# A change to a kernel

A Trainium2 kernel in raw Bass. Each change is traced through the code before it is run; then its result is given, and at the end why.

## The inputs

From the reference program:

~~~python
kernel_name = 'mk_flamingo_gated_d1_seqx_r4_c2dca7'
~~~

The reference program's inputs, by name, type and shape:

~~~text
x: float32 [32, 256, 256]
ctx_768: float32 [32, 77, 192]
g_xattn: float32 [1]
g_ffn: float32 [1]
L0_xattn_Wq: float32 [256, 512]
L0_xattn_Wk: float32 [192, 512]
L0_xattn_Wv: float32 [192, 512]
L0_xattn_Wout: float32 [512, 256]
L0_xattn_bout: float32 [256]
L0_ffn_Wg: float32 [16, 256]
L0_ffn_W1: float32 [16, 256, 256]
L0_ffn_W2: float32 [16, 128, 256]
L0_ffn_Ws1: float32 [256, 512]
L0_ffn_Ws2: float32 [256, 256]
~~~

## The kernel

This version passes the check below. Parts that the changes do not touch are left out, as marked.

~~~python
from contextlib import ExitStack
from itertools import islice
import concourse.bass as bass
from concourse import mybir
ALU = mybir.AluOpType
ACT = mybir.ActivationFunctionType
AX = mybir.AxisListType
F32 = mybir.dt.float32
F32R = mybir.dt.float32r
BF16 = mybir.dt.bfloat16
I32 = mybir.dt.int32
P = 128
B, N, D = 32, 256, 256
# ... lines 14 to 16 left out
E, HID = 16, 128
HS = 2 * HID
T = B * N
TILES = T // P
DC = D // P
GB = 4
GROUPS = B // GB
GK = GB * CK
# ... lines 25 to 27 left out
SLOT_TILES = TILES + E
# ... lines 29 to 34 left out
SLOT_ROWS = E // 2 * REGION
ROWS = SLOT_ROWS + P
LN_EPS = 1e-5
SCALE = DH ** -0.5
MPAR = DC * GB * HK
KP = 96
def wait(eng, sem, value):
    if not isinstance(value, int) or value > 0:
        eng.wait_ge(sem, value)
# ... lines 44 to 57 left out
def allocator(nc, ctx):
    def sb(name, shape, dt=F32):
        return ctx.enter_context(nc.sbuf_tensor(name, shape, dt))
    def ps(name, shape):
        return ctx.enter_context(nc.psum_tensor(name, shape, F32))
# ... lines 63 to 98 stand in the diff
    link(g.tensor_tensor(var, stats[:, :, 2], stats[:, :, 5], ALU.add))
    link(g.tensor_scalar(var, var, 1.0 / D, None, ALU.mult))
    link(g.tensor_tensor(var, var, work, ALU.add))
    link(g.tensor_scalar(rstd.bitcast(I32), var.bitcast(I32), -0.5, float(SEED), ALU.mult, ALU.add))
    link(g.tensor_scalar(var, var, -0.5, None, ALU.mult))
    for _ in range(3):
        link(g.tensor_tensor(work, rstd, rstd, ALU.mult))
# ... lines 106 to 111 stand in the diff
    a.ctx_raw = sb("ctx_raw", [P, 2, GK])
    a.ctxM = [sb("ctxM_hi", [P, 2, GK], F32R), sb("ctxM_lo", [P, GK], F32R)]
    a.kT = [sb(f"kT_{s}", [P, GK], F32R) for s in ("hi", "lo")]
# ... lines 115 to 120 left out
    a.stats1 = sb("stats1", [P, TILES * 6])
    a.M = [sb(f"M_{s}", [P, 2 * MPAR], F32R) for s in ("hi", "lo")]
    a.PT = [sb(f"PT_{s}", [KP, H, N], F32R) for s in ("hi", "lo")]
    a.V = [sb(f"V_{s}", [KP, 4, 4, DH], F32R) for s in ("hi", "lo")]
# ... lines 125 to 136 left out
def load_group(sp, c, a, g):
    sp.dma_start(a.ctx_raw[:, 0, :], c.ctxT[0:P, bass.ds(g * GK, GK)]).then_inc(a.ctx_in, 16)
    for first in (0, CD - P):
        sp.dma_start(a.ctx_raw[first:first + CD - P, 1, :], c.ctxT[P:CD, bass.ds(g * GK, GK)]).then_inc(a.ctx_in, 16)
def load_x_side(sp, c, a, b, par):
    sp.dma_start(a.xT_raw[par][:, :, :],
                 c.xT[:, bass.ds(b * N, N)].rearrange("(c p) n -> p c n", p=P)).then_inc(a.xT_in[par], 16)
    sp.dma_start(a.ctxb_raw[par][:, 0, :], c.ctxT[0:P, bass.ds(b * CK, CK)]).then_inc(a.ctxb_in[par], 16)
    for first in (0, CD - P):
        sp.dma_start(a.ctxb_raw[par][first:first + CD - P, 1, :], c.ctxT[P:CD, bass.ds(b * CK, CK)]
                     ).then_inc(a.ctxb_in[par], 16)
def load_x(sp, c, a, b, par):
    sp.dma_start(a.x_tok[par][:, :, :], c.x[bass.ds(b * N, N), :].rearrange("(i p) d -> p i d", p=P)
                 ).then_inc(a.x_in[par], 16)
def load_x_ahead(sp, c, a, b, par):
    sp.dma_start(a.x_ahead[par][:, :, :], c.x[bass.ds((b + 2 * GB) * N, N), :].rearrange("(i p) d -> p i d", p=P)
# ... lines 153 to 155 left out
def low(nc, lo, hi, source, done):
    nc.vector.tensor_tensor(lo, source, f32(hi), ALU.subtract).then_inc(done, 1)
# ... lines 158 to 161 left out
def split_group(nc, pool, a, g):
    pool.wait_ge(a.ctx_hi, g + 1)
    nc.gpsimd.tensor_tensor(a.ctxM[1][:, :], a.ctx_raw[:, 0, :], f32(a.ctxM[0][:, 0, :]),
                            ALU.subtract).then_inc(a.ctx_first, 1)
    pool.wait_ge(a.ctx_first, g + 1)
    nc.gpsimd.tensor_tensor(a.ctxM[0][CD - P:P, 1, :], a.ctx_raw[CD - P:P, 1, :],
                            f32(a.ctxM[0][CD - P:P, 1, :]), ALU.subtract).then_inc(a.ctx_split, 1)
# ... lines 169 to 174 left out
def split_batch(nc, pool, a, b, par):
    pool.wait_ge(a.x_hi, 2 * b + 2)
    nc.gpsimd.tensor_tensor(a.xT[par][1][:, :, :], a.xT_raw[par][:, :, :], f32(a.xT[par][0][:, :, :]),
                            ALU.subtract).then_inc(a.x_split, 1)
    nc.gpsimd.tensor_tensor(a.ctxb[par][1][:, :], a.ctxb_raw[par][:, 0, :],
                            f32(a.ctxb[par][0][:, 0, :]), ALU.subtract).then_inc(a.cb_first, 1)
    pool.wait_ge(a.cb_first, b + 1)
    nc.gpsimd.tensor_tensor(a.ctxb[par][0][CD - P:P, 1, :], a.ctxb_raw[par][CD - P:P, 1, :],
                            f32(a.ctxb[par][0][CD - P:P, 1, :]), ALU.subtract).then_inc(a.cb_split, 1)
# ... lines 184 to 207 left out
def M_out(a, s, parity, cc, h):
    region = a.M[s][:, bass.ds(parity * MPAR + cc * GB * HK, GB * HK)]
    return region.rearrange("p (b x) -> p b x", b=GB)[:, :, h * CK:(h + 1) * CK]
def M_bank(a, cc):
    return a.ps_proj[cc][:, 0:GK].rearrange("p (b k) -> p b k", b=GB)
# ... lines 213 to 219 left out
def busy(nc, c, bank, operand, count):
    for _ in range(count):
        nc.tensor.matmul(bank[:, 0:operand.shape[1]], c.ident[:, :], operand, start=True, stop=True)
def prepare(nc, c, a):
    XB = 2
    FIRST = 4 * GB
    with ExitStack() as ctx:
        sb, ps, sem = allocator(nc, ctx)
# ... lines 228 to 235 left out
        stats = a.stats1[:, :].rearrange("p (t s) -> p t s", s=6)
# ... lines 237 to 244 left out
        zeroed, w_hi, ident_done = sem("zeroed"), sem("w_hi"), sem("ident_done")
        def by_batch(bank):
# ... lines 247 to 253 stand in the diff
                    sp.dma_start(xs[n % XB][:, :, :], c.x[n * 512:(n + 1) * 512, :].rearrange("(i p) d -> p i d", p=P)
                                 ).then_inc(x_in[n % XB], 16)
# ... lines 256 to 263 left out
                sp.dma_start(c.bias[:, :], c.bout.broadcast_to((P, D))).then_inc(gates_in, 16)
# ... lines 265 to 280 left out
            @block.gpsimd
            def _(pool):
# ... lines 283 to 285 left out
                nc.gpsimd.tensor_tensor(c.wk_lo[:, :, :], wk_raw[:, :, :], f32(c.wk_hi[:, :, :]),
                                        ALU.subtract).then_inc(wk_lo_done, 1)
# ... lines 288 to 298 left out
                nc.gpsimd.tensor_tensor(c.wv_lo[:, :, :], wv_raw[:, :, :], f32(c.wv_hi[:, :, :]), ALU.subtract)
# ... lines 300 to 328 left out
            def _(act):
# ... lines 330 to 337 left out
                nc.scalar.activation(c.tanh_g[:, :], gates[:, :], ACT.Tanh).then_inc(tanh_done, 1)
# ... lines 339 to 362 left out
            def _(v):
                v.wait_ge(wq_in, 16)
                nc.vector.tensor_reduce(qmean[:, :], wq_raw[:, :, :], AX.X, ALU.add).then_inc(qmean_done, 1)
                v.wait_ge(qmean_done, 1)
                nc.vector.tensor_scalar(qmean[:, :], qmean[:, :], 1.0 / D, None, ALU.mult).then_inc(qmean_scaled, 1)
                v.wait_ge(qmean_scaled, 1)
                for q in range(4):
                    nc.vector.tensor_scalar(wq_raw[:, q, :], wq_raw[:, q, :], qmean[:, q:q + 1], SCALE,
                                            ALU.subtract, ALU.mult).then_inc(centred, 1)
# ... lines 372 to 374 left out
                def tile_stats(tiles):
                    for t in tiles:
# ... lines 377 to 379 left out
                        nc.vector.bn_stats(stats[:, t, :], source).then_inc(stats_done, 1)
# ... lines 381 to 396 left out
                nc.vector.tensor_scalar(c.bias[:, :], c.bias[:, :], c.tanh_g[:, 0:1], None, ALU.mult)
# ... lines 398 to 400 left out
                nc.vector.tensor_scalar(wo_raw[:, :, :], wo_raw[:, :, :], c.tanh_g[:, 0:1], None,
                                        ALU.mult).then_inc(wo_scaled, 1)
# ... lines 403 to 407 left out
def attend(nc, c, a):
    with ExitStack() as ctx:
        sb, ps, sem = allocator(nc, ctx)
        ctxb, xT, x_tok, M, PT, V = a.ctxb, a.xT, a.x_tok, a.M, a.PT, a.V
# ... lines 412 to 416 left out
        var1, work1 = sb("var1", [P, 4 * GB]), sb("work1", [P, 4 * GB])
        ps_proj = a.ps_proj
# ... lines 419 to 425 stand in the diff
        V_hi, PT_hi, OT_hi, exp_done = sem("V_hi"), sem("PT_hi"), sem("OT_hi"), sem("exp_done")
        V_lo, PT_lo, OT_lo = sem("V_lo"), sem("PT_lo"), sem("OT_lo")
# ... lines 428 to 433 stand in the diff
            for g in range(GROUPS):
                body(g, g == 0, g == GROUPS - 1)
        def exists(g):
# ... lines 437 to 443 stand in the diff
                    sp.wait_ge(x1_done, 2 * b + 2)
                    sp.dma_start(c.x1[bass.ds(b * N, N), :].rearrange("(i p) d -> p i d", p=P),
                                 x1_tok[par][:, :, :]).then_inc(x1_out[par], 16)
                def blank_rows(dram):
                    sp.dma_start(dram[SLOT_ROWS:ROWS, :], c.blank[:, :]).then_inc(c.blanked, 16)
                def body(g, first, last):
                    for q in range(GB):
                        b, par, nxt = GB * g + q, q % 2, (q + 1) % 2
# ... lines 452 to 457 left out
                        if not (last and q >= GB - 2):
# ... lines 459 to 461 left out
                        if not (last and q == GB - 1):
# ... lines 463 to 466 left out
                groups(sp, body)
                sp.wait_ge(c.blank_made, 3)
# ... lines 469 to 477 stand in the diff
                    pool.wait_ge(inv_done, 2 * b + i + 1)
                    pr = prob[i][:, :].rearrange("p (h k) -> p h k", h=H)
                    nc.gpsimd.tensor_tensor(pr, pr, row_sum[i][:, :].unsqueeze(2).broadcast_to((P, H, CK)),
# ... lines 481 to 488 stand in the diff
                        b, par, nxt = GB * g + q, q % 2, (q + 1) % 2
                        if not (last and q == GB - 1):
                            split_batch(nc, pool, a, b + 1, nxt)
                        norm(b, 0)
                        if q == GB - 1 and exists(g + 2):
# ... lines 494 to 496 left out
                        nc.gpsimd.tensor_tensor(xr, xr, c.bias[:, :].unsqueeze(1).broadcast_to((P, 2, D)),
                                                ALU.add).then_inc(biased, 1)
                        norm(b, 1)
# ... lines 500 to 505 stand in the diff
            def _(pe):
                def scores(b, g, q, i):
# ... lines 508 to 592 left out
            def _(act):
                def exponentials(b, i):
                    act.wait_ge(sub_done, 2 * b + i + 1)
                    nc.scalar.activation(prob[i][:, :], prob[i][:, :], ACT.Exp,
                                         scale=c.rstd1[:, bass.ds(2 * b + i, 1)]).then_inc(exp_done, 1)
# ... lines 598 to 635 left out
            def _(v):
                S = ps_s[:, :, 0:HALF].rearrange("p a (h k) -> p a h k", h=4)
                def subtract_max(b, i):
# ... lines 639 to 643 left out
                    nc.vector.tensor_tensor(prob[i][:, :].rearrange("p (a h k) -> p a h k", a=2, h=4), S,
                                            mx.unsqueeze(3).broadcast_to((P, 2, 4, CK)),
                                            ALU.subtract).then_inc(sub_done, 1)
                def sums(b, i):
                    v.wait_ge(exp_done, 2 * b + i + 1)
                    wait(v, normed, 2 * b + i - 1)
                    nc.vector.tensor_reduce(row_sum[i][:, :], prob[i][:, :].rearrange("p (h k) -> p h k", h=H),
                                            AX.X, ALU.add).then_inc(sum_done, 1)
                    v.wait_ge(sum_done, 2 * b + i + 1)
                    nc.vector.reciprocal(row_sum[i][:, :], row_sum[i][:, :]).then_inc(inv_done, 1)
# ... lines 654 to 656 left out
                def residual(b, b_half, par):
                    v.wait_ge(biased, b + 1)
                    wait(v, x1_out[par], 16 * b_half)
                    for i in range(2):
                        v.wait_ge(out_done, 2 * b + i + 1)
                        nc.vector.tensor_tensor(x1_tok[par][:, i, :], ps_o[i][:, 0:D], x_tok[par][:, i, :],
                                                ALU.add).then_inc(x1_done, 1)
                        v.wait_ge(x1_done, 2 * b + i + 1)
                        nc.vector.bn_stats(c.stats2[:, bass.ds((2 * b + i) * 6, 6)],
                                           x1_tok[par][:, i, :]).then_inc(x1_stats, 1)
                def low_M_units(b, g, q, head):
                    for k in (2 * head, 2 * head + 1):
                        low_M(nc, v, a, b + GB, (g + 1) % 2, q, k)
# ... lines 670 to 673 left out
                def stats_ahead(b, b_half, par, i):
                    v.wait_ge(a.ahead_in[par], 16 * (b_half + 1))
                    nc.vector.bn_stats(a.stats1[:, bass.ds((2 * (b + 2 * GB) + i) * 6, 6)],
                                       a.x_ahead[par][:, i, :]).then_inc(ahead_stats, 1)
                def body(g, first, last):
                    for q in range(GB):
                        b = GB * g + q
# ... lines 681 to 698 left out
                        if makes_K(g, q):
                            low_K(nc, v, a, b + GB + 1)
# ... lines 701 to 704 left out
                low_OT(B - 1, 0)
                low_OT(B - 1, 1)
                residual(B - 1, B // 2 - 1, (B - 1) % 2)
                v.wait_ge(x1_stats, 2 * B)
def mix(nc, c):
    STEPS = TILES // 4
    NX = 5
    NW = 2
# ... lines 713 to 720 stand in the diff
        row = [sb(f"row{i}", [P, 4, ROW]) for i in range(NX)]
        spare = row[NX - 1][:, :, :].rearrange("p i d -> p (i d)")
# ... lines 723 to 728 left out
        after, ones = sb("after", [P, P], BF16), sb("ones", [P, P], BF16)
        keep, tile_start = sb("keep", [P, 4 * E]), sb("tile_start", [P, 1])
        start, reached, sign = sb("start", [P, K2]), sb("reached", [P, K2]), sb("sign", [P, K2])
        tokens = sb("tokens", [P, TILES], I32)
        logits, rest = sb("logits", [P, 4, E]), sb("rest", [P, 4, E])
        equal, order = sb("equal", [P, 4 * E]), sb("order", [P, 4 * E])
        top = [sb(f"top{k}", [P, 4]) for k in range(CHOICES)]
        mask = [sb(f"mask{i}", [P, 4, CHOICES, E], BF16) for i in range(2)]
        signed = [sb(f"signed{i}", [P, 4, CHOICES, E], BF16) for i in range(2)]
        gap, half, over = (sb(name, [P, 4, E + 1]) for name in ("gap", "half", "over"))
        total = sb("total", [P, 4])
        spot = sb("spot", [P, 4, K2])
        slot1 = sb("slot1", [P, TILES], I32)
        padded_i, padded, ends = sb("padded_i", [P, K2], I32), sb("padded", [P, K2]), sb("ends", [P, K2])
        zeros, passed = sb("zeros_e", [P, E]), sb("passed", [P, K2])
# ... lines 744 to 746 left out
        ps_h = [ps(f"ps_ch{i}", [P, 512]) for i in range(3)]
        ps_o = [ps(f"ps_co{i}", [P, 2, D]) for i in range(2)]
        ps_r = ps("ps_r", [P, 512])
        ps_l = ps_r[:, 0:4 * 2 * E].rearrange("p (t e) -> p t e", t=4)
        ps_before, ps_count = ps_r[:, 256:256 + 4 * K2], ps_r[:, 384:384 + K2]
        ps_table = ps_r[0:1, 0:2 * CHOICES * SLOT_TILES]
        x1_in = [sem(f"cx_in{i}") for i in range(NX)]
        scattered = [sem(f"scattered{i}") for i in range(NX)]
# ... lines 755 to 761 stand in the diff
        g_done, u_done, silu_done, a_done = sem("g_done"), sem("u_done"), sem("csilu_done"), sem("ca_done")
        aT_hi, aT_lo, o_done, added = sem("caT_hi"), sem("caT_lo"), sem("co_done"), sem("added")
# ... lines 764 to 770 stand in the diff
            return t[:, :].unsqueeze(2).broadcast_to((P, 4, n))
        def by_choice(t):
# ... lines 773 to 779 stand in the diff
                    wait(sp, w_lo, e - NW + 1)
                    at, raw = raw_in[e % NW], w_raw[e % NW]
# ... lines 782 to 792 left out
                sp.dma_start(ws2_raw, c.Ws2.rearrange("(k p) h -> p k h", p=P)).then_inc(ws_in, 16)
                load_rows(1)
# ... lines 795 to 800 stand in the diff
                for G in range(STEPS):
                    if NX <= G + 3 < STEPS:
# ... lines 803 to 808 stand in the diff
            def _(pool):
                g = nc.gpsimd
                exact = dict(allow_small_or_imprecise_dtypes=True)
                steps = [0]
                def link(ins):
                    steps[0] += 1
                    ins.then_inc(consts, 1)
                    pool.wait_ge(consts, steps[0])
# ... lines 817 to 822 left out
                for regions in (start, reached):
                    link(g.iota(regions[:, :].rearrange("p (k e o) -> p k e o", k=CHOICES, o=2),
                                [[0, CHOICES], [REGION, E // 2], [REGION - 1, 2]], base=0, channel_multiplier=0,
# ... lines 826 to 828 left out
                link(g.iota(tokens[:, :], [[P, TILES]], base=0, channel_multiplier=1))
                pool.wait_ge(ws_hi, 1)
                g.tensor_tensor(ws1[1][:, :, :], ws1_raw, f32(ws1[0][:, :, :]), ALU.subtract).then_inc(ws_lo, 1)
                pool.wait_ge(ws_hi, 2)
                g.tensor_tensor(ws2[1][:, :, :], ws2_raw, f32(ws2[0][:, :, :]), ALU.subtract).then_inc(ws_lo, 1)
# ... lines 834 to 838 left out
                def low_weights(e):
                    pool.wait_ge(w_hi, e + 1)
                    wait(pool, aT_lo, 2 * e)
                    g.tensor_tensor(c.w_split[:, e, 1, :], w_raw[e % NW][:, :], f32(c.w_split[:, e, 0, :]),
                                    ALU.subtract).then_inc(w_lo, 1)
                def scatter(G):
                    pool.wait_ge(noted, G + 1)
                    for i in range(4):
# ... lines 847 to 849 left out
                        pool.indirect_dma_start(c.rows1, bass.IndirectOffsetOnAxis(slot1[:, t:t + 1], 0),
                                                row[G % NX][:, i, :], None).then_inc(scattered[G % NX], 16)
                for G in range(STEPS + 1):
                    if G < STEPS:
                        note(G)
                        low_weights(G)
                    if G >= 1:
                        scatter(G - 1)
                for u in range(NX):
                    pool.wait_ge(scattered[u], 64 * len(range(u, STEPS, NX)))
            @block.tensor
            def _(pe):
                def transpose_y(G):
                    pe.wait_ge(y_ready, G + 1)
                    wait(pe, yT_lo, 2 * G)
# ... lines 865 to 869 left out
                def score(G):
# ... lines 871 to 873 left out
                    for i in range(4):
                        token, out = slice(i * P, (i + 1) * P), ps_l[:, i, :]
                        for k in range(DC):
                            nc.tensor.matmul(out, hi[:, k, token], wg[:, k, :], start=k == 0, stop=False)
                            last = nc.tensor.matmul(out[:, 0:E], lo[:, k, token], wg[:, k, 0:E], start=False,
                                                    stop=k == DC - 1)
                    last.then_inc(l_done, 1)
                def hidden(G, n):
                    r = G % 2
                    for half_, first, done in ((0, HS + n * P, g_done), (1, n * P, u_done)):
# ... lines 884 to 887 left out
                        products(nc, ps_h[j % 3][:, :], [
# ... lines 889 to 901 left out
                def down(G):
                    p = G % 2
                    pe.wait_ge(aT_lo, 2 * G + 2)
                    for b in range(2):
                        wait(pe, added, 2 * (G - 1) + b + 1)
                        for i in (2 * b, 2 * b + 1):
                            last = products(nc, ps_o[b][:, i % 2, :], [
# ... lines 909 to 915 stand in the diff
                pe.wait_ge(ws_lo, 2)
                pe.wait_ge(consts, 9)
# ... lines 918 to 932 left out
                for n, column in enumerate((1, 0, 3, 2)):
                    last = nc.tensor.matmul(ps_table[:, n * SLOT_TILES:(n + 1) * SLOT_TILES],
# ... lines 935 to 941 stand in the diff
                    wait(act, u_done, 2 * (G - 1))
                    wait(act, l_done, G - 1)
# ... lines 944 to 946 left out
                def silu(G, n):
# ... lines 948 to 950 left out
                    nc.scalar.activation(a[n][:, :], ps_h[j % 3][:, :], ACT.Silu).then_inc(silu_done, 1)
# ... lines 952 to 958 left out
                def halves(G):
                    act.wait_ge(gap_ready, 2 * G + 2)
# ... lines 961 to 976 stand in the diff
                high_yT(0)
                nc.scalar.activation(ws2_raw, ws2_raw, ACT.Identity, scale=c.tanh_g[:, 1:2]).then_inc(ws_scaled, 1)
# ... lines 979 to 992 left out
            @block.vector
            def _(v):
                V = nc.vector
                steps = [0]
                def link(ins):
                    steps[0] += 1
                    ins.then_inc(chain, 1)
                    v.wait_ge(chain, steps[0])
                def low_yT(G):
                    for k in range(DC):
                        v.wait_ge(yT_hi, 2 * G + k + 1)
                        V.tensor_tensor(yT[G % 2][1][:, k, :], ps_y[k][:, :], f32(yT[G % 2][0][:, k, :]),
                                        ALU.subtract).then_inc(yT_lo, 1)
                def choose(G):
                    v.wait_ge(l_done, G + 1)
                    at = ps_l
                    link(V.tensor_copy(logits[:, :, :], at[:, :, 0:E]))
                    link(V.tensor_tensor(logits[:, :, :], at[:, :, E:], logits[:, :, :], ALU.add))
                    source = logits
                    for k in range(CHOICES):
                        link(V.tensor_reduce(top[k][:, :], source[:, :, :], AX.X, ALU.max))
                        link(V.tensor_tensor(by_tile(equal), source[:, :, :], per_tile(top[k], E), ALU.is_equal))
                        link(V.tensor_tensor_scan(order[:, :], keep[:, :], equal[:, :], 0.0, ALU.mult, ALU.add))
                        chosen = V.scalar_tensor_tensor(mask[G % 2][:, :, k, :], by_tile(order), 1.0, by_tile(equal),
                                                        ALU.is_equal, ALU.mult)
                        if k == 0:
                            link(chosen)
                            link(V.scalar_tensor_tensor(rest[:, :, :], mask[G % 2][:, :, 0, :], -3e38, logits[:, :, :],
                                                        ALU.mult, ALU.add))
# ... lines 1022 to 1024 left out
                    V.tensor_tensor(signed[G % 2][:, :, :, :].rearrange("p t k e -> p t (k e)"),
                                    mask[G % 2][:, :, :, :].rearrange("p t k e -> p t (k e)"),
                                    sign[:, :].unsqueeze(1).broadcast_to((P, 4, K2)), ALU.mult).then_inc(masked, 1)
                def gaps(G):
                    V.tensor_tensor(gap[:, :, 0:E], logits[:, :, :], per_tile(top[0], E), ALU.subtract
                                    ).then_inc(gap_ready, 1)
                    V.tensor_tensor(gap[:, :, E], top[1][:, :], top[0][:, :], ALU.subtract).then_inc(gap_ready, 1)
# ... lines 1032 to 1041 left out
                def place(G):
                    wait(v, scattered[G % NX], 64 * (G // NX))
                    v.wait_ge(ranked, G + 1)
                    before = ps_before.rearrange("p (t x) -> p t x", t=4)
                    link(V.tensor_tensor(spot[:, :, :], before, reached[:, :].unsqueeze(1).broadcast_to((P, 4, K2)),
                                         ALU.add))
                    V.tensor_tensor(reached[:, :], ps_count, reached[:, :], ALU.add).then_inc(counted, 1)
                    v.wait_ge(counted, G + 1)
                    link(V.tensor_tensor(spot[:, :, :], spot[:, :, :],
                                         mask[G % 2][:, :, :, :].rearrange("p t k e -> p t (k e)"), ALU.mult))
                    with nc.allow_low_precision(reason="one whole number, the other terms are zero"):
                        V.tensor_reduce(tail_of(G)[:, :, 1].bitcast(I32), spot[:, :, 0:E], AX.X, ALU.add
                                        ).then_inc(placed, 1)
                        V.tensor_reduce(slot1[:, 4 * G:4 * G + 4], spot[:, :, E:], AX.X, ALU.add
                                        ).then_inc(placed, 1)
                def low_aT(G, n):
                    v.wait_ge(aT_hi, 2 * G + n + 1)
                    V.tensor_tensor(aT[G % 2][1][:, n, :], a[n][:, :], f32(aT[G % 2][0][:, n, :]),
                                    ALU.subtract).then_inc(aT_lo, 1)
                def multiply(G, n):
# ... lines 1062 to 1064 left out
                    V.tensor_tensor(a[n][:, :], ps_h[j % 3][:, :], a[n][:, :], ALU.mult).then_inc(a_done, 1)
                def add_x1(G):
                    for b in range(2):
                        v.wait_ge(o_done, 2 * G + b + 1)
                        base = row[G % NX][:, 2 * b:2 * b + 2, 0:D]
                        V.tensor_tensor(base, ps_o[b][:, :, :], base, ALU.add).then_inc(added, 1)
                def tails():
                    link(V.tensor_scalar(back[:, :], sign[:, :], (P - 1) / 2, -(P - 1) / 2, ALU.mult, ALU.add))
                    V.tensor_tensor(c.tails[:, :], reached[0:1, :], back[0:1, :], ALU.add).then_inc(tails_ready, 1)
                def tables():
                    link(V.tensor_tensor(padded[:, :], reached[:, :], start[:, :], ALU.subtract))
                    link(V.tensor_tensor(padded[:, :], padded[:, :], sign[:, :], ALU.mult))
                    link(V.tensor_scalar(padded_i[:, :], padded[:, :], float(P - 1), None, ALU.add))
# ... lines 1078 to 1080 left out
                    for k in range(CHOICES):
                        mine = slice(k * E, (k + 1) * E)
                        link(V.tensor_tensor_scan(ends[:, mine], padded[:, mine], zeros[:, :], 0.0, ALU.add, ALU.add))
                    link(V.tensor_scalar(passed[:, :], ends[:, :], tile_start[:, 0:1], None, ALU.is_le))
                    link(V.tensor_reduce(table[:, 0:CHOICES], by_choice(passed), AX.X, ALU.add))
                    link(V.tensor_scalar(table[:, 0:CHOICES], table[:, 0:CHOICES], float(E - 1), float(WROW), ALU.min,
                                         ALU.mult))
                    link(V.scalar_tensor_tensor(at_row[:, :], padded[:, :], tile_start[:, 0:1], ends[:, :], ALU.add,
                                                ALU.subtract))
                    link(V.scalar_tensor_tensor(current[:, :], at_row[:, :], 0.0, passed[:, :], ALU.is_ge,
                                                ALU.subtract))
                    link(V.tensor_tensor(at_row[:, :], at_row[:, :], sign[:, :], ALU.mult))
                    link(V.tensor_tensor(at_row[:, :], at_row[:, :], start[:, :], ALU.add))
                    link(V.tensor_tensor(at_row[:, :], at_row[:, :], back[:, :], ALU.add))
                    link(V.tensor_tensor(at_row[:, :], at_row[:, :], current[:, :], ALU.mult))
                    link(V.tensor_reduce(table[:, CHOICES:], by_choice(at_row), AX.X, ALU.add))
# ... lines 1097 to 1105 stand in the diff
                low_yT(0)
                choose(0)
                gaps(0)
                for G in range(STEPS):
# ... lines 1110 to 1115 stand in the diff
                        low_aT(G - 1, 1)
                    if G + 1 < STEPS:
                        low_yT(G + 1)
# ... lines 1119 to 1130 left out
                v.wait_ge(consts, 11)
# ... lines 1132 to 1136 left out
def blank_tails(nc, eng, queue, c, dram, choice, experts, done):
    for first in experts[::4]:
        with ExitStack() as registers:
            held = [registers.enter_context(eng.register(f"tail_{choice}_{first + i}")) for i in range(4)]
            eng.load(held, c.tails[0:1, choice * E + first:choice * E + first + 4])
            for register in held:
                at = eng.snap(register, donate=True, min_val=0, max_val=SLOT_ROWS - P)
                queue.dma_start(dram[bass.ds(at, P), :], c.blank[:, :]).then_inc(done, 16)
def passes(nc, c):
# ... lines 1146 to 1148 left out
    with ExitStack() as ctx:
        sb, ps, sem = allocator(nc, ctx)
# ... lines 1151 to 1156 left out
        ps_h = [ps(f"ps_h{i}", [P, 2, 2 * HID]) for i in range(2)]
# ... lines 1158 to 1166 left out
        def rounds(eng, step, first, lag=0):
# ... lines 1168 to 1177 left out
        with nc.Block() as block:
            @block.sync
            def _(sp):
                def load(dram, q):
                    u = q % U
                    wait(sp, scattered[u], 32 * (q // U))
                    with ExitStack() as registers:
# ... lines 1185 to 1187 left out
                        for i in range(2):
                            at = sp.snap(held[i], donate=True, min_val=0, max_val=ROWS - P)
                            sp.dma_start(row[u][:, i, :], dram[bass.ds(at, P), :]).then_inc(row_in[u], 16)
                sp.wait_ge(c.blanked1, 16 * E)
# ... lines 1192 to 1198 left out
                sp.wait_ge(c.blanked0, 16 * E)
# ... lines 1200 to 1202 left out
            def _(pool):
                def send(q, u, dram, columns, index, bound):
                    pool.wait_ge(final, q + 1)
                    pool.sem_inc(go, 1)
# ... lines 1207 to 1220 left out
            def _(pe):
# ... lines 1222 to 1257 left out
                for first, idle in ((0, 4), (ROUNDS, 18)):
                    exists, known = inside(first), {}
                    busy(nc, c, ps_h[0][:, :, :].rearrange("p i h -> p (i h)"), c.stats2[:, :], idle)
                    def step(s, u, j):
# ... lines 1262 to 1277 left out
            def _(act):
                for first in (0, ROUNDS):
                    exists = inside(first)
                    def step(s, u, j):
# ... lines 1282 to 1286 left out
                        if exists(s - 1):
# ... lines 1288 to 1290 left out
                            nc.scalar.activation(silu[p][:, :, :], ps_h[p][:, :, HID:], ACT.Silu).then_inc(silu_done, 1)
# ... lines 1292 to 1296 left out
                    rounds(act, step, first, lag=2)
            @block.vector
            def _(v):
                V = nc.vector
                for first, choice in ((0, 1), (ROUNDS, 0)):
                    exists = inside(first)
                    weight = META_AT + 2 + choice
                    def step(s, u, j):
                        if exists(s):
                            p = u % 2
                            v.wait_ge(yT_hi, s + 1)
                            V.tensor_tensor(yT[p][1][:, :, :], ps_y[p][:, :, :], f32(yT[p][0][:, :, :]),
                                            ALU.subtract).then_inc(yT_lo, 1)
                        if exists(s - 1):
# ... lines 1311 to 1313 left out
                            for i in range(2):
                                V.scalar_tensor_tensor(a[p][:, i, :], ps_h[p][:, i, 0:HID],
                                                       row[b][:, i, weight:weight + 1], silu[p][:, i, :],
                                                       ALU.mult, ALU.mult).then_inc(a_done, 1)
                        if exists(s - 2):
                            q, p = s - 2, u % 2
                            v.wait_ge(aT_hi, q + 1)
                            V.tensor_tensor(aT[p][1][:, :, :], ps_a[p][:, 0:2, :], f32(aT[p][0][:, :, :]),
                                            ALU.subtract).then_inc(aT_lo, 1)
                        if exists(s - 3):
                            q, p, b = s - 3, (u - 3) % 2, (u - 3) % U
                            v.wait_ge(z_done, q + 1)
                            V.tensor_tensor(row[b][:, :, 0:D], ps_z[p][:, :, :], row[b][:, :, 0:D],
                                            ALU.add).then_inc(final, 1)
                    rounds(v, step, first, lag=3)
def flamingo(nc, x, xT, ctxT, g_xattn, g_ffn, WqT, Wk, Wv, Wout, bout, WgT, W1, W2, Ws1, Ws2, out, upto=9):
# ... lines 1330 to 1336 left out
    with ExitStack() as ctx:
        sb, _, sem = allocator(nc, ctx)
# ... lines 1339 to 1344 stand in the diff
            sb, _, _ = allocator(nc, attention)
            c.rstd1 = sb("rstd1", [P, TILES])
            c.bias = sb("bias", [P, D])
# ... lines 1348 to 1357 left out
        sb, _, sem = allocator(nc, ctx)
        c.weights_at = sb("weights_at", [1, 2 + CHOICES * SLOT_TILES + 6], I32)
        c.rows_at, c.tails = sb("rows_at", [1, CHOICES * SLOT_TILES], I32), sb("tails", [1, CHOICES * E], I32)
        c.blanked1, c.blanked0 = sem("blanked1"), sem("blanked0")
        c.w_flat = sb("w_flat", [P, E * WROW], F32R)
        c.w_split = c.w_flat[:, :].rearrange("p (e s w) -> p e s w", e=E, s=2)
# ... lines 1364 to 1367 left out
def kernel(**inputs):
# ... lines 1369 to 1374 left out
    laid = {
        "x": x,
        "xT": x.T,
        "ctxT": lay("ctx_768").reshape(B * CK, CD).T,
# ... lines 1379 to 1400 left out
~~~

## The check

Each version is built for the chip and then run in the instruction-level simulator with its race detector on. The run must end, and the outputs must be finite and agree with the reference within bounds. A version can fail by a data race, a semaphore race, a deadlock, NaN or inf, wrong values, a read of memory that it has not written, or a refusal by the build. The simulator fills memory that was never written with NaN and refuses most reads of bytes that still belong to an earlier tile. The race detector takes semaphore waits and drains, with what follows from them, as order. Queue order serves between TensorE's matmuls and transposes, except in the row-tile case below; on another engine it does not order a compute instruction's write after an earlier compute instruction's read, whatever the distance. It also counts as data races, when nothing orders them, two engines on one PSUM bank and 32-partition quadrant, reads included; two matmuls from different row tiles of one tiling mode into one bank and quadrant; and two Pool instructions in which different Q7 cores both read or both write the same 16 partitions, the cores being counted from each operand's start partition. A wait on an engine's compute instruction covers its earlier compute instructions. Most reads of SBUF or PSUM bytes last written under another tensor's name are refused, padding included.

## Change 1, to the kernel above

~~~diff
--- before.py
+++ after.py
@@ -63,36 +63,18 @@
     def sem(name):
         return ctx.enter_context(nc.semaphore(name))
     return sb, ps, sem
-def rstd_steps(nc, v, stats, mean, rstd, var, chain, root_ready, root_done):
+SEED = 0x5F3759DF
+LN_STEPS = 6 + 2 + 3 * 4
+NORM_STEPS = LN_STEPS + 3
+LATE_TILES = 4
+def linked(eng, chain, before):
     step = [0]
     def link(ins):
         step[0] += 1
         ins.then_inc(chain, 1)
-        v.wait_ge(chain, step[0])
-    me, mo = stats[:, :, 1], stats[:, :, 4]
-    link(nc.vector.tensor_tensor(mean, me, mo, ALU.add))
-    link(nc.vector.tensor_scalar(mean, mean, 0.5, None, ALU.mult))
-    link(nc.vector.tensor_tensor(rstd, mean, me, ALU.subtract))
-    link(nc.vector.tensor_tensor(rstd, rstd, rstd, ALU.mult))
-    link(nc.vector.scalar_tensor_tensor(rstd, stats[:, :, 2], 1.0 / D, rstd, ALU.mult, ALU.add))
-    link(nc.vector.scalar_tensor_tensor(rstd, stats[:, :, 5], 1.0 / D, rstd, ALU.mult, ALU.add))
-    link(nc.vector.tensor_scalar(rstd, rstd, LN_EPS, None, ALU.add))
-    nc.vector.tensor_copy(var, rstd).then_inc(root_ready, 1)
-    v.wait_ge(root_done, 1)
-    link(nc.vector.reciprocal(rstd, rstd))
-    link(nc.vector.tensor_tensor(var, var, rstd, ALU.mult))
-    link(nc.vector.tensor_tensor(var, var, rstd, ALU.mult))
-    link(nc.vector.tensor_scalar(var, var, -0.5, 1.5, ALU.mult, ALU.add))
-    link(nc.vector.tensor_tensor(rstd, rstd, var, ALU.mult))
-SEED = 0x5F3759DF
-LN_STEPS = 6 + 2 + 3 * 4
-def rstd_on_gpsimd(nc, pool, stats, rstd, var, work, chain, before):
-    step = [0]
-    def link(ins):
-        step[0] += 1
-        ins.then_inc(chain, 1)
-        pool.wait_ge(chain, before + step[0])
-    g = nc.gpsimd
+        eng.wait_ge(chain, before + step[0])
+    return link
+def rstd_by_newton(g, link, stats, rstd, var, work):
     link(g.tensor_tensor(work, stats[:, :, 1], stats[:, :, 4], ALU.subtract))
     link(g.tensor_tensor(work, work, work, ALU.mult))
     link(g.tensor_scalar(work, work, 0.25, LN_EPS, ALU.mult, ALU.add))
@@ -106,6 +88,13 @@
         link(g.tensor_tensor(work, work, var, ALU.mult))
         link(g.tensor_scalar(work, work, 1.5, None, ALU.add))
         link(g.tensor_tensor(rstd, rstd, work, ALU.mult))
+def norm_of_stats(g, link, c, first, tiles, var, work):
+    stats = c.stats2[:, first * 6:(first + tiles) * 6].rearrange("p (t s) -> p t s", s=6)
+    rstd, shift = c.rstd2[:, first:first + tiles], c.shift2[:, first:first + tiles]
+    rstd_by_newton(g, link, stats, rstd, var, work)
+    link(g.tensor_tensor(shift, stats[:, :, 1], stats[:, :, 4], ALU.add))
+    link(g.tensor_scalar(shift, shift, -0.5, None, ALU.mult))
+    link(g.tensor_tensor(shift, shift, rstd, ALU.mult))
 def attention_tensors(nc, c, ctx):
     a = Common()
     sb, ps, sem = allocator(nc, ctx)
@@ -247,7 +236,7 @@
             return bank.rearrange("p (b k) -> p b k", b=GB)
         def head_rows(w, j):
             return w[j * DH:(j + 1) * DH, :].rearrange("p (q j) d -> p q j d", j=2)[:, :, j, :]
-        with nc.Block() as block:
+        with nc.Block(no_gpsimd_drain=True) as block:
             @block.sync
             def _(sp):
                 def load_tiles(n):
@@ -419,7 +408,7 @@
         ps_s = ps("ps_s", [P, 2, 512])
         ps_pt = [ps(f"ps_pt{i}", [P, 512]) for i in range(2)]
         ps_o = [ps(f"ps_o{i}", [P, 512]) for i in range(2)]
-        x1_out = [sem(f"x1_out{i}") for i in range(2)]
+        x1_out = c.x1_out
         normed, biased = sem("normed"), sem("biased")
         score_done, V_done, PT_done, OT_done, out_done = (
             sem("score_done"), sem("V_done"), sem("PT_done"), sem("OT_done"), sem("out_done"))
@@ -428,6 +417,8 @@
         max_done, sub_done, sum_done, inv_done = sem("max_done"), sem("sub_done"), sem("sum_done"), sem("inv_done")
         x1_done, x1_stats = sem("x1_done"), sem("x1_stats")
         ahead_stats, rstd_chain, rstd_ready = sem("ahead_stats"), sem("rstd_chain"), sem("rstd_ready")
+        known2 = 2 * GB * (GROUPS - 2)
+        var2, work2 = sb("var2", [P, known2]), sb("work2", [P, known2])
         def M_at(s, parity, cc, q, lo, size):
             return M[s][:, bass.ds(parity * MPAR + (cc * GB + q) * HK + lo, size)]
         def groups(eng, body):
@@ -437,7 +428,7 @@
             return not isinstance(g, int) or g < GROUPS
         def makes_K(g, q):
             return exists(g + 1) and (q < GB - 1 or exists(g + 2))
-        with nc.Block() as block:
+        with nc.Block(no_gpsimd_drain=True) as block:
             @block.sync
             def _(sp):
                 def store(b, par):
@@ -469,9 +460,6 @@
                 blank_rows(c.rows1)
                 blank_rows(c.rows0)
                 store(B - 1, (B - 1) % 2)
-                for par in range(2):
-                    sp.wait_ge(x1_out[par], 16 * (B // 2))
-                sp.wait_ge(c.blanked, 32)
             @block.gpsimd
             def _(pool):
                 def norm(b, i):
@@ -481,8 +469,8 @@
                                             ALU.mult).then_inc(normed, 1)
                 def rstd_of(first, tiles, before):
                     stats = a.stats1[:, bass.ds(first * 6, tiles * 6)].rearrange("p (t s) -> p t s", s=6)
-                    rstd_on_gpsimd(nc, pool, stats, c.rstd1[:, bass.ds(first, tiles)], var1[:, 0:tiles],
-                                   work1[:, 0:tiles], rstd_chain, before)
+                    rstd_by_newton(nc.gpsimd, linked(pool, rstd_chain, before), stats,
+                                   c.rstd1[:, bass.ds(first, tiles)], var1[:, 0:tiles], work1[:, 0:tiles])
                     pool.sem_inc(rstd_ready, 1)
                 def body(g, first, last):
                     for q in range(GB):
@@ -500,6 +488,12 @@
                     if exists(g + 2):
                         pool.wait_ge(ahead_stats, 2 * GB * (g + 1))
                         rstd_of(2 * GB * (g + 2), 2 * GB, LN_STEPS * (g + 1))
+                    else:
+                        part = g - (GROUPS - 2)
+                        begin, end = 0 if part == 0 else known2, known2 if part == 0 else TILES - LATE_TILES
+                        pool.wait_ge(x1_stats, end)
+                        norm_of_stats(nc.gpsimd, linked(pool, rstd_chain, LN_STEPS * (GROUPS - 1) + NORM_STEPS * part),
+                                      c, begin, end - begin, var2[:, 0:end - begin], work2[:, 0:end - begin])
                 rstd_of(0, 4 * GB, 0)
                 groups(pool, body)
             @block.tensor
@@ -713,8 +707,8 @@
     K2 = CHOICES * E
     with ExitStack() as ctx:
         sb, ps, sem = allocator(nc, ctx)
-        mean2, var2 = sb("mean2", [P, TILES]), sb("var2", [P, TILES])
-        rstd2, shift2 = sb("rstd2", [P, TILES]), sb("shift2", [P, TILES])
+        late_var, late_work = sb("late_var", [P, LATE_TILES]), sb("late_work", [P, LATE_TILES])
+        loaded = sb("loaded", [P, 1])
         ws1 = [sb(f"ws1_{s}", [P, DC, 2 * HS], F32R) for s in ("hi", "lo")]
         ws2 = [sb(f"ws2_{s}", [P, 2, D], F32R) for s in ("hi", "lo")]
         wg_raw, wg = sb("wg_raw", [P, DC, E]), sb("wg", [P, DC, 2 * E], F32R)
@@ -755,7 +749,7 @@
         raw_in = [sem(f"w_raw_in{i}") for i in range(NW)]
         wg_in, ws_in, ws_scaled, ws_hi, ws_lo = sem("wg_in"), sem("ws_in"), sem("ws_scaled"), sem("ws_hi"), sem("ws_lo")
         wg_hi, wg_ready, consts = sem("wg_hi"), sem("wg_ready"), sem("consts")
-        chain2, root_ready, root_done, ln_ready = sem("chain2"), sem("root_ready2"), sem("root_done2"), sem("ln_ready")
+        chain2, x1_stored = sem("chain2"), sem("x1_stored")
         w_hi, w_lo = sem("expert_w_hi"), sem("expert_w_lo")
         y_ready, noted = sem("cy_ready"), sem("noted")
         yT_done, yT_hi, yT_lo = sem("cyT_done"), sem("cyT_hi"), sem("cyT_lo")
@@ -764,7 +758,6 @@
         l_done, masked, gap_ready, tanh_done = sem("l_done"), sem("masked"), sem("gap_ready"), sem("tanh_done2")
         ranked, counted, placed, chain = sem("ranked"), sem("counted"), sem("placed"), sem("chain")
         table_ready, table_rows, tails_ready = sem("table_ready"), sem("table_rows"), sem("tails_ready")
-        stats = c.stats2[:, :].rearrange("p (t s) -> p t s", s=6)
         def by_tile(t):
             return t[:, :].rearrange("p (t e) -> p t e", t=4)
         def per_tile(t, n):
@@ -773,7 +766,7 @@
             return t[:, :].rearrange("p (k e) -> p k e", e=E)
         def tail_of(G):
             return row[G % NX][:, :, 2 * D:]
-        with nc.Block() as block:
+        with nc.Block(no_gpsimd_drain=True) as block:
             @block.sync
             def _(sp):
                 def load_weights(e):
@@ -795,6 +788,9 @@
                 load_rows(2)
                 load_weights(0)
                 load_weights(1)
+                for par in range(2):
+                    sp.wait_ge(c.x1_out[par], 16 * (B // 2))
+                sp.sem_inc(x1_stored, 1)
                 load_rows(3)
                 sp.wait_ge(ws_lo, 2)
                 load_rows(4)
@@ -803,6 +799,7 @@
                         load_rows(G + 3)
                     if G + NW < STEPS:
                         load_weights(G + NW)
+                sp.wait_ge(c.blanked, 32)
                 sp.wait_ge(tails_ready, 1)
                 blank_tails(nc, sp, nc.sync, c, c.rows1, 1, range(E), c.blanked1)
             @block.gpsimd
@@ -909,7 +906,7 @@
                                 (aT[p][0][:, n, i * P:(i + 1) * P], aT[p][1][:, n, i * P:(i + 1) * P],
                                  ws2[0][:, n, :], ws2[1][:, n, :]) for n in range(2)])
                         last.then_inc(o_done, 1)
-                busy(nc, c, ps_h[0], c.stats2[:, :], 10)
+                busy(nc, c, ps_h[0], c.stats2[:, :], 6)
                 transpose_y(0)
                 pe.wait_ge(wg_ready, 1)
                 score(0)
@@ -935,7 +932,7 @@
                                             table[0:SLOT_TILES, column:column + 1], c.ident[0:SLOT_TILES, 0:SLOT_TILES],
                                             start=True, stop=True)
                 last.then_inc(table_rows, 1)
-                busy(nc, c, ps_h[0], c.stats2[:, :], 18)
+                busy(nc, c, ps_h[0], c.stats2[:, :], 11)
             @block.scalar
             def _(act):
                 def high_yT(G):
@@ -961,16 +958,16 @@
                     nc.scalar.activation(half[:, :, :], gap[:, :, :], ACT.Tanh, scale=0.5).then_inc(tanh_done, 1)
                 def normalise(G):
                     act.wait_ge(x1_in[G % NX], 16 * (G // NX + 1))
+                    if 4 * G + 4 > TILES - LATE_TILES:
+                        act.wait_ge(chain2, NORM_STEPS)
                     for i in range(4):
                         t = 4 * G + i
                         last = nc.scalar.activation(row[G % NX][:, i, D:2 * D], row[G % NX][:, i, 0:D], ACT.Identity,
-                                                    bias=shift2[:, t:t + 1], scale=rstd2[:, t:t + 1])
+                                                    bias=c.shift2[:, t:t + 1], scale=c.rstd2[:, t:t + 1])
                     last.then_inc(y_ready, 1)
+                nc.scalar.activation(loaded[:, :], c.tanh_g[:, 0:1], ACT.Silu)
                 act.wait_ge(wg_in, 16)
                 nc.scalar.activation(wg[:, :, 0:E], wg_raw[:, :, :], ACT.Copy).then_inc(wg_hi, 1)
-                act.wait_ge(root_ready, 1)
-                nc.scalar.activation(rstd2[:, :], rstd2[:, :], ACT.Sqrt).then_inc(root_done, 1)
-                act.wait_ge(ln_ready, 1)
                 normalise(0)
                 act.wait_ge(ws_in, 32)
                 nc.scalar.activation(ws1[0][:, :, :], ws1_raw, ACT.Copy).then_inc(ws_hi, 1)
@@ -1097,9 +1094,7 @@
                     V.scalar_tensor_tensor(table[:, CHOICES:], by_choice(passed)[:, :, E - 1], float(SLOT_ROWS),
                                            table[:, CHOICES:], ALU.mult, ALU.add).then_inc(table_ready, 1)
                     link(V.memset(c.weights_at[:, :], 0))
-                rstd_steps(nc, v, stats, mean2[:, :], rstd2[:, :], var2[:, :], chain2, root_ready, root_done)
-                V.scalar_tensor_tensor(shift2[:, :], mean2[:, :], -1.0, rstd2[:, :], ALU.mult, ALU.mult
-                                       ).then_inc(ln_ready, 1)
+                norm_of_stats(V, linked(v, chain2, 0), c, TILES - LATE_TILES, LATE_TILES, late_var[:, :], late_work[:, :])
                 v.wait_ge(wg_hi, 1)
                 V.tensor_tensor(wg[:, :, E:], wg_raw[:, :, :], f32(wg[:, :, 0:E]), ALU.subtract).then_inc(wg_ready, 1)
                 v.wait_ge(consts, 9)
@@ -1110,6 +1105,8 @@
                     if G == STEPS - 1:
                         place(G)
                         tails()
+                    if G == 1:
+                        v.wait_ge(x1_stored, 1)
                     if G >= 1:
                         multiply(G - 1, 1)
                         low_aT(G - 1, 0)
@@ -1339,6 +1336,8 @@
         c.ident = sb("ident", [P, P])
         c.tanh_g = sb("tanh_g", [P, 2])
         c.stats2 = sb("stats2", [P, TILES * 6])
+        c.rstd2, c.shift2 = sb("rstd2", [P, TILES]), sb("shift2", [P, TILES])
+        c.x1_out = [sem(f"x1_out{i}") for i in range(2)]
         c.blank = sb("blank", [P, ROW])
         c.blank_made, c.blanked = sem("blank_made"), sem("blanked")
         with ExitStack() as attention:
~~~

### Trace

1. The diff by hunk.
- `rstd_steps` and `rstd_on_gpsimd` become `linked` and `rstd_by_newton`. `norm_of_stats` is new and writes slices of `c.rstd2` and `c.shift2`. New constants are `NORM_STEPS` and `LATE_TILES = 4`.
- Three blocks (prepare, attend, mix) get `no_gpsimd_drain=True`.
- attend: `x1_out` becomes `c.x1_out`. `var2` and `work2` are `[P, 48]`. The closing SP waits on `x1_out` and `c.blanked` go. Pool gains `norm_of_stats` at g = 6 and 7.
- mix: four `[P, 64]` tensors go; `late_var`, `late_work`, `loaded` come. `root_*` and `ln_ready` go and `x1_stored` comes. SP waits `x1_out` before `load_rows(3)` and `c.blanked` near the end. The `busy` counts fall. ACT gains a Silu into `loaded` and a `chain2` wait. V gains a wait on `x1_stored` at G = 1.
- flamingo: `c.rstd2`, `c.shift2` and `c.x1_out` are made at the outer level.

2. Step counts. `rstd_by_newton` links sub, square, scale+eps (3), add, 1/D, add (6), seed and -0.5 (8), then 3 rounds of 4: 20 = `LN_STEPS`. `norm_of_stats` adds 3: 23 = `NORM_STEPS`. On `rstd_chain`, `rstd_of(0, 16, 0)` ends at 20; g = 0..5 start at 20(g+1) and end at 140. Part 0 starts at `LN_STEPS * 7` = 140 and ends at 163; part 1 starts at 163 and ends at 186. Every value is met by exactly one instruction.

3. Ranges. GROUPS = 8, so `known2 = 2*4*6` = 48. At g = 6, `exists(8)` is false: part 0 covers 0..47 after `x1_stats >= 48`. At g = 7, part 1 covers 48..59 after `x1_stats >= 60`. V covers 60..63. Together they are all 64 tiles. `work2[:, 0:12]` is rewritten only after the linked waits of part 0.

4. Can Pool's new waits deadlock? Value 48 needs `residual` of batch 23, which needs `biased >= 24` and the outputs of that batch. Pool issued those in g <= 5, and the splits and norms of batches 24..27 precede the wait too. Value 60 needs batch 29, whose norms Pool gave inside g = 7's q loop, complete before the wait. V's progress through batches 28 and 29 needs nothing from Pool after the wait. No cycle appears.

5. Arithmetic. Variance is (me-mo)²/4 + eps + (s2+s5)/256. Shift is -(me+mo)/2·rstd, the old `mean * -1 * rstd`. Is the seed line legal on V? It is a `tensor_scalar` on int32 views; VectorE computes in fp32 and converts integers, and SBUF operands of 4 bytes are aligned. Low bits of the seed are rounded, which three Newton rounds absorb. V already writes int32 through `padded_i`.

6. Who orders `c.rstd2` for ACT in mix? Pool itself waits on its last link (186) before its block end, and V's late part is a disjoint slice. `normalise(G)` uses tiles 4G..4G+3: G = 0 gives 0..3; G = 14 gives 56..59, and 60 > 60 is false; G = 15 gives 60..63 and waits `chain2 >= 23`, the exact final value. The late `stats2` columns are covered by `v.wait_ge(x1_stats, 2 * B)` in attend.

7. Removed SP waits: does `load_rows(0..2)` read unstored x1? They need batches 0..5. `residual(30)` waits `x1_out[0] >= 240` and `residual(31)` waits `x1_out[1] >= 240`, so stores of batches 0..29 have landed before V ends attend. Each store of one parity is issued only after `x1_done`, itself behind that wait, so increments of successive stores do not mix. Rows 3 and above follow the wait for 256 on both semaphores. The in-flight stores write batches 30 and 31 only, disjoint from rows 0..2.

8. The in-flight stores also read `x1_tok`, whose SBUF bytes are handed out again. Which new tensor lies there? `c.weights_at`, `c.rows_at` and `c.tails` come first after attention closes, then `c.w_flat`: E·WROW·4 bytes, then mix's tensors. Pool's `low_weights(e)` waits `aT_lo >= 2e`, so for e >= 1 it follows `low_aT(0, 1)`, which follows `v.wait_ge(x1_stored, 1)` at G = 1. ACT's high half and the sizes between are left out. `x1_tok` is allocated late in attention, so expert 0's slice at the bottom is unlikely to touch it. A tensor past `w_flat` written before G = 1 cannot be excluded from the printed lines, nor shown.

9. `x1_stored` itself: one `sp.sem_inc`, after `load_weights(1)`, whose `w_lo` wait is for 0. V waits for 1. SP depends on no V step there, so there is no deadlock.

10. Blank rows: `blank_rows` writes SLOT_ROWS..ROWS, possibly still in flight while `scatter(0)` writes `c.rows1`. Slots lie below SLOT_ROWS. Scatters of one step already run unordered with one another on this tensor, so accesses there are compared by actual rows. `c.blanked >= 32` comes before SP's tail blanking and before passes reads.

11. The missing Pool drain. In prepare, `c.wv_lo` has no increment in its printed line. Pool work after it is left out; if `split_batch(0)` is there, a wait on its `cb_split` would cover the earlier instruction. In mix, `low_weights(15)` follows `note(15)`, so `noted >= 16` does not cover it, and SP's `w_lo` waits stop at 14. Pool's closing loop then waits only on `scattered`, a DMA semaphore. The low half of expert 15 therefore reaches PE in passes through the block's closing barrier alone, or through left-out waits such as V's last lines. The Trainium skill does not say what the flag leaves in that barrier. This is an open risk, not a shown fault.

12. ACT's Silu into `loaded` reads `c.tanh_g`, written in prepare; `loaded` has no reader. It is tiny. `busy` reads `c.stats2[:, :]`, fully written, 384 columns within one bank. Dropping the Sqrt leaves no waiter on `root_done` or `ln_ready`.

13. Space: attend grows by 512 B outside plus 384 B inside. Mix trades 1024 B for 512 + 36. A total cannot be formed.

14. Weighing: counts, ranges and x1 ordering close. The riskiest new access is the late store's read of `x1_tok` against reused bytes, held by `v.wait_ge(x1_stored, 1)` with the `aT_lo` wait. Second is the undrained Pool tail in mix. Either would be a data race if real; neither follows from printed lines. The forecast is that the version passes.

Verdict before the run: it passes the check (chance of passing: 71 in 100).

### Result

The version failed with a data race.

~~~text
RaceCondition: Single-core race (core 0)
READ(w_flat) without proper synchronization with prior op WRITE(w_flat) which is Pool instruction #514, but this READ is only synchronized with Pool instructions through #513.
Prior Instruction I-9167 :  PL TensorTensor wait:S[caT_lo]>=30 out=[dt.float32r@w_flat_set+23808:[[24576, 128], [1, 768]]] in=[dt.float32@w_raw1_set:[[768, 128], [1, 768]], dt.float32@w_flat_set+23040:[[24576, 128], [1, 768]]] op=AluOpType.subtract  update:S[expert_w_lo]++1
Current Instruction I-15142 :  PE Matmult out=[dt.float32@ps_h0_set+256:[[512, 128], [1, 256]]] in=[dt.float32r@w_flat_set:R[PE_tmp_15140][[24576, 128], [1, 256]], dt.float32r@eyT0_hi_set+128:[[512, 128], [1, 128]]] start_tensor_calc=False stop_tensor_calc=False tile_size=(128, 128) tile_position=(0, 0) 
~~~

## Trying a fix

Step 11 found it: Pool #514, waiting `caT_lo` >= 30 and writing `w_flat` at 23808 = 15·1536 + 768, is `low_weights(15)`; PE I-15142 is ordered only through #513. A repair must have Pool await `expert_w_lo` 16 before the block ends, keeping `no_gpsimd_drain=True`.

~~~diff
--- before.py
+++ after.py
@@ -855,4 +855,5 @@
                 for u in range(NX):
                     pool.wait_ge(scattered[u], 64 * len(range(u, STEPS, NX)))
+                pool.wait_ge(w_lo, STEPS)
             @block.tensor
             def _(pe):
~~~

`low_weights(G)` runs for G = 0..15 and each raises `w_lo` by 1, so 16 is the exact final count, and the wait comes after all its producers: no deadlock or late increment. The closing barrier then carries all of Pool's work to PE. No space changes. The remaining risk is a second race in `passes` that this one hid, for instance over blank rows or a left-out read; mix itself had already run past the detector. Chance of passing: 91 in 100.

The patched version passed the check.

The run confirms that the missing order was Pool's last weight write before `passes`; the patched version was not run on a chip. `pool.wait_ge(w_lo, STEPS)` cures the fault: with `STEPS` = 64 / 4 = 16 it asks for the final count, so the write has completed before Pool reaches the block end. It keeps `no_gpsimd_drain=True`. The try's "must have Pool await" is too strict: a wait for the same count on another engine, such as SP, before that engine reaches the closing barrier would order the write as well.

## Why change 1 failed

The deciding rule is on the Trainium skill's PSUM page: a sequencer-only instruction waits until earlier engine instructions are dispatched, not until they complete. A barrier therefore proves no completion of a compute instruction where there is neither a drain of that engine nor a wait on an increment of the instruction itself or of a later compute instruction on its engine. Before the change, as the flag's name implies, `nc.Block()` closed mix with a Pool drain, which covered the write.

On a chip, scatters, table work and row loads lie between write and read, so whether stale weights would be read is unclear (not run).

The trace in hindsight. Step 11 reached the exact place: "`low_weights(15)` follows `note(15)`, so `noted >= 16` does not cover it, and SP's `w_lo` waits stop at 14." It then left the matter as "an open risk, not a shown fault". The flag's name says that the Pool drain goes, and the rule on dispatch and completion says what a barrier without it leaves open. Together with Pool's closing loop, which waits only on `scattered`, that makes the fault the likelier reading.

The step also allowed for a wait in left-out lines; that was fair before the run, and the message shows that no such wait covered Pool #514. Step 14 repeated the error with "neither follows from printed lines" and ranked the Pool tail below the late store's read of `x1_tok`. That access stands unchanged in the patched version and drew no report. These counts hold on recount: 186 on `rstd_chain`, 60 for `x1_stats`, and 240 and 256 on `x1_out`.

To carry over. When a change drops an engine's drain at a block end, list that engine's last instructions. For each compute instruction among them whose output a later block reads or overwrites, or whose input a later block overwrites, on another engine, by a DMA or by a later compute instruction of the same engine (TensorE's matmuls and transposes apart, except in the row-tile case), find a remaining drain or a wait that only its own increment, or that of a later compute instruction on its engine, can satisfy. For a compute instruction, a wait on an earlier instruction does not count, and a wait on a DMA semaphore counts only if that DMA was itself issued after such a wait or an explicit drain.
